# A change to a kernel

A Trainium2 kernel in raw Bass. Each change is traced through the code before it is run; then its result is given, and at the end why.

## The inputs

From the reference program:

~~~python
kernel_name = 'mk_seq_postln_d1_jaxref_r8_e3c83c'
~~~

The reference program's inputs, by name, type and shape:

~~~text
L0_attn_hidden_states: float32 [8, 512, 256]
L0_attn_W_qkvz: float32 [256, 12288]
L0_attn_W_ba: float32 [256, 64]
L0_attn_conv_weight: float32 [8192, 4]
L0_attn_A_log: float32 [32]
L0_attn_dt_bias: float32 [32]
L0_attn_norm_weight: float32 [128]
L0_attn_W_out: float32 [4096, 256]
L0_ffn_W_up: float32 [1024, 256]
L0_ffn_W_gate: float32 [1024, 256]
L0_ffn_W_down: float32 [256, 1024]
~~~

## The kernel

This version passes the check below. Parts that the changes do not touch are left out, as marked.

~~~python
import numpy as np
import concourse.bass as bass
from concourse import mybir
from contextlib import ExitStack
B, S, H = 8, 512, 256
NK, R, D = 16, 2, 128
NV = NK * R
KT = H // 128
C = 128
NC = S // C
NB = B * NC
NU = NC * R
# ... lines 13 to 17 left out
LEVELS = 6
E = 1024
ET = E // 128
ESC = 256.0
KINDS = 3
SMALL = NC * KINDS * R
HSC = 16.0
EPS, LN_EPS, TERN_EPS = 1e-6, 1e-5, 1e-8
f32, f32r, f16, bf16, u16 = mybir.dt.float32, mybir.dt.float32r, mybir.dt.float16, mybir.dt.bfloat16, mybir.dt.uint16
ALU, ACT, AX = mybir.AluOpType, mybir.ActivationFunctionType, mybir.AxisListType
ds = bass.ds
class Signal:
    def __init__(self, nc, ctx, name, per=1):
        self.sem, self.per = ctx.enter_context(nc.semaphore(name)), per
    def at(self, it, n):
        return it * self.per + n
    def wait(self, engine, it, n):
        if isinstance(it, int) and not 0 <= it < ITS:
            return False
        engine.wait_ge(self.sem, self.at(it, n))
        return True
def build(nc, io):
    with ExitStack() as ctx:
        def sb(name, shape, dt=f32):
            return ctx.enter_context(nc.sbuf_tensor(name, shape, dt))
# ... lines 43 to 48 left out
        with ExitStack() as attention:
            def sa(name, shape, dt=f32):
                return attention.enter_context(nc.sbuf_tensor(name, shape, dt))
# ... lines 52 to 64 left out
def gates(nc, io, m):
    x_dram, w_dram = m["x_dram"], m["w_dram"]
    yacc, ident, wout_dram, vec, cw, rowv, rows_dram = (m[k] for k in ("yacc", "ident", "wout_dram", "vec", "cw", "rowv", "rows_dram"))
    with ExitStack() as ctx:
        def sb(name, shape, dt=f32):
            return ctx.enter_context(nc.sbuf_tensor(name, shape, dt))
        def signal(name, per=1):
            return Signal(nc, ctx, name, per)
# ... lines 73 to 133 left out
        def _(sp):
# ... lines 135 to 141 left out
            def store(b):
# ... lines 143 to 145 left out
            def load_w(f):
# ... lines 147 to 184 left out
        def _(pe):
            pe.wait_ge(consts_in.sem, LOADED)
            def project(b, p):
# ... lines 188 to 239 left out
        def _(ve):
            links = [0]
            def link(ins):
                links[0] += 1
                ins.then_inc(chain.sem, 1)
                ve.wait_ge(chain.sem, links[0])
# ... lines 246 to 316 left out
def delta_rule(nc, io, m):
# ... lines 318 to 320 left out
    with ExitStack() as ctx:
        def sb(name, shape, dt=f32):
            return ctx.enter_context(nc.sbuf_tensor(name, shape, dt))
        def signal(name, per=1):
            return Signal(nc, ctx, name, per)
# ... lines 326 to 335 left out
        small = [sb(f"small{p}", [128, NC, KINDS, R]) for p in range(2)]
# ... lines 337 to 340 left out
        convs = sb("conv", [128, 4, S])
        conv = [convs[:, c, :] for c in range(4)]
        fones = sb("fones", [128, 128])
        fsum = sb("fsum", [128, 3])
        fscale = sb("fscale", [128, 3])
        fhalf = sb("fhalf", [128, 2, 3])
# ... lines 347 to 358 left out
        vt = [home[:, 1, :].rearrange("p (n h d) -> p n h d", n=NC, h=R), sb("vt1", [128, NC, R, D])]
        zs = [home[:, 2, :].rearrange("p (n h d) -> p n h d", n=NC, h=R), sb("zs1", [128, NC, R, D])]
        kw = [sb(f"kw{p}", [128, NC, R, D]) for p in range(2)]
        a32 = sb("a32", [128, NU, C])
# ... lines 363 to 368 left out
        u32 = [sb(f"u32{p}", [128, NU, C]) for p in range(2)]
        attn = [sb(f"attn{p}", [128, NU, C]) for p in range(2)]
# ... lines 371 to 380 left out
        ps = [ctx.enter_context(nc.psum_tensor(f"ps{i}", [128, 512], f32)) for i in range(8)]
# ... lines 382 to 386 left out
        ff_bank = ps[6]
# ... lines 388 to 418 left out
        turn_mm, squares, eps_in, rnorm, keys_copied = signal("turn_mm", 4), signal("squares", 2), signal("eps_in"), signal("rnorm"), signal("keys_copied")
        rk_out, rk_in, kf_ready = signal("rk_out", 16), signal("rk_in", 16), signal("kf_ready")
        qsum_ready = signal("qsum_ready")
        kq_ready, vt_ready, kw_ready = signal("kq_ready"), signal("vt_ready", 2), signal("kw_ready", 2)
        gram_mm, row_masked, decay_ready, attn_ready, sys_ready, sys_diag, sys_rounded = (
            signal(n, 2) for n in ("gram_mm", "row_masked", "decay_ready", "attn_ready", "sys_ready", "sys_diag", "sys_rounded"))
        u_first, t_first_mm, p_mm, p_ready, t_mm, u_mm = signal("u_first", 2), signal("t_first_mm", 2), signal("p_mm", LEVELS), signal("p_ready", LEVELS), signal("t_mm", LEVELS), signal("u_mm", LEVELS)
        u_ready, t_ready, t_first_ready = signal("u_ready", LEVELS), signal("t_ready", LEVELS), signal("t_first_ready", 2)
        low_ready, resid_mm, resid_ready, fix_mm, inv_ready = (signal(n, 2) for n in ("low_ready", "resid_mm", "resid_ready", "fix_mm", "inv_ready"))
        ks_mm, qs_mm, res_ready, y_mm, y_ready, upd_mm, intra_mm, qe_ready, st_ready, o_ready = (
            signal(*a) for a in (("ks_mm", 3), ("qs_mm", 3), ("res_ready", 4), ("y_mm", 4), ("y_ready", 4), ("upd_mm", 3),
                                 ("intra_mm", 4), ("qe_ready", 3), ("st_ready", 3), ("o_ready", 4)))
        gated, o_squares, o_eps, o_rnorm, o_normed, o_turn_mm, xt_ready, out_mm, added = (
            signal(n, 2) for n in ("gated", "o_squares", "o_eps", "o_rnorm", "o_normed", "o_turn_mm", "xt_ready", "out_mm", "added"))
        xt_low = signal("xt_low", 2)
# ... lines 434 to 443 stand in the diff
        NCONST = 3
        MADE = 3
        def at(offset, *names):
            return [(offset, *name) for name in names]
        g0, g1 = 0, 1
# ... lines 449 to 483 stand in the diff
        def steps(engine, **parts):
            def step(s, p):
                for offset, stage, *n in ORDER:
                    if stage in parts and not (isinstance(s, int) and not 0 <= s + offset < ITS):
                        parts[stage](s + offset, (p + offset) % 2, *n)
            for s in range(-FAR, LOOP[0]):
                step(s, s % 2)
            with engine.Fori(LOOP[0] // 2, LOOP[1] // 2) as j:
                step(2 * j, 0)
                step(2 * j + 1, 1)
            for s in range(LOOP[1], ITS - NEAR):
                step(s, s % 2)
        @block.sync
        def _(sp):
# ... lines 498 to 501 left out
            def load_w(a, p, _):
                proj_mm.wait(sp, a - 1, 4)
                sp.dma_start(w_dst[:, :, 0:S], w_dram[ds(a // B, 1)].rearrange("a p q n -> p (a q) n")[:, :, 0:S]).then_inc(w_in.sem, 16)
            def load_wz(a, p, _):
                z_mm.wait(sp, a - 1, 2)
                sp.dma_start(w_dst[:, :, S:WCOL], w_dram[ds(a // B, 1)].rearrange("a p q n -> p (a q) n")[:, :, S:WCOL]).then_inc(wz_in.sem, 16)
            def load_x(a, p, _):
# ... lines 509 to 511 left out
            def load_raw(a, p, _):
                ws_low.wait(sp, a - 1, 1)
                sp.dma_start(wraw[:, :, :], w_columns(io, ds((a + AHEAD * B) % ITS, 1))).then_inc(wraw_in.sem, 16)
            def store_split(a, p, _):
# ... lines 516 to 519 left out
            def load_rows(a, p, _):
# ... lines 521 to 523 left out
            def store_norm(a, p, _):
                sp.wait_ge(rnorm.sem, rnorm.at(a, 1))
                rk_in.wait(sp, a - 1, 16)
                sp.dma_start(rk_dram[0].rearrange("(i n) -> i n", n=NC), rn[:, :]).then_inc(rk_out.sem, 16)
            def load_norm(a, p, _):
# ... lines 529 to 531 left out
            def load_wout(b, p, _):
                out_mm.wait(sp, b - 2, 2)
                sp.dma_start(wo[p][:, :, :, :].bitcast(f32), wout_dram[ds(b // B, 1)].rearrange("a p w h n -> p (a w) h n")).then_inc(wo_in[p].sem, 16)
            def ff_load(a, p, q):
# ... lines 536 to 546 left out
                sp.dma_start(FF_RAW[q].rearrange("p (k n) -> p k n", k=k), src.rearrange("(k p) n -> p k n", p=128)).then_inc(ff_in[q].sem, 16)
            steps(sp, ff_load=ff_load, load_w=load_w, load_wz=load_wz, load_x=load_x, load_raw=load_raw, store_split=store_split, load_rows=load_rows, store_norm=store_norm, load_norm=load_norm, load_wout=load_wout)
        @block.tensor
        def _(pe):
            pe.wait_ge(made.sem, made.at(0, MADE))
            PASSES = [(k, pw, px) for k in range(KT) for pw, px in ((0, 0), (0, 1), (1, 0))]
            def project(a, p, c):
# ... lines 554 to 560 left out
                if c == V0:
                    vt_ready.wait(pe, a - 1, 2) or tapped.wait(pe, a, convolved(K))
                if c == V1:
                    tapped.wait(pe, a, convolved(Q))
# ... lines 565 to 568 left out
            def project_z(a, p, g):
                if g == 0:
                    pe.wait_ge(wz_in.sem, wz_in.at(a, 16))
                if g == g0:
                    squares.wait(pe, a, 2)
# ... lines 574 to 582 left out
            def turn(a, p, c):
# ... lines 584 to 596 left out
            def gram(a, p, g):
# ... lines 598 to 608 left out
            def t_first(a, p, g):
# ... lines 610 to 616 left out
            def p_product(a, p, l):
# ... lines 618 to 623 left out
                last.then_inc(p_mm.sem, 1)
            def t_product(a, p, l):
# ... lines 626 to 630 left out
                last.then_inc(t_mm.sem, 1)
            def u_product(a, p, l):
                for u in range(NU):
                    last = nc.tensor.matmul(packed_unit(u_bank, u), pl[l][:, u, :], half_unit(u16_, u, l, 1), start=True, stop=True)
                last.then_inc(u_mm.sem, 1)
            def resid_product(a, p, g):
                pe.wait_ge(t_ready.sem, t_ready.at(a, LEVELS))
                pe.wait_ge(u_ready.sem, u_ready.at(a, LEVELS))
                pe.wait_ge(low_ready.sem, low_ready.at(a, g + 1))
# ... lines 640 to 643 left out
                last.then_inc(resid_mm.sem, 1)
            def fix_product(a, p, g):
# ... lines 646 to 649 left out
                last.then_inc(fix_mm.sem, 1)
            def keys_state(b, p, n):
                pe.wait_ge(st_ready.sem, st_ready.at(b, n))
                pe.wait_ge(y_ready.sem, y_ready.at(b, n))
                nc.tensor.matmul(ks_at, kq[p][:, n, 0, :], st[:, :, :], start=True, stop=True).then_inc(ks_mm.sem, 1)
            def queries_state(b, p, n):
                pe.wait_ge(st_ready.sem, st_ready.at(b, n))
                pe.wait_ge(o_ready.sem, o_ready.at(b, n))
                nc.tensor.matmul(qs_at, kq[p][:, n, 1, :], st[:, :, :], start=True, stop=True).then_inc(qs_mm.sem, 1)
            def y(b, p, n):
# ... lines 660 to 666 left out
                last.then_inc(y_mm.sem, 1)
# ... lines 668 to 678 left out
            def intra_product(b, p, n):
# ... lines 680 to 688 left out
                last.then_inc(intra_mm.sem, 1)
            def o_turn(b, p, g):
                pe.wait_ge(o_normed.sem, o_normed.at(b, g + 1))
                if g == g0:
                    keys_copied.wait(pe, b + 2, 1) or added.wait(pe, b - 1, 2) or vt_ready.wait(pe, b + 1, 1)
                if g == g1:
                    attn_ready.wait(pe, b + 2, 2) or added.wait(pe, b, 1)
# ... lines 696 to 698 left out
            def out_product(b, p, g):
# ... lines 700 to 702 left out
                if g == g0:
                    xt_low.wait(pe, b, 1)
                if g == g1:
                    vt_ready.wait(pe, b + 2, 1) or xt_low.wait(pe, b, 2)
                passes = [(h, px, pw) for h in range(R) for px, pw in ((0, 0), (0, 1), (1, 0))]
                for i in range(2):
                    for j, (h, px, pw) in enumerate(passes):
                        last = nc.tensor.matmul(out_bank[g][:, i * H:(i + 1) * H], xt[:, px, unit(2 * g + i, h), :], wo[p][:, pw, h, :],
                                                start=(j == 0), stop=(j == len(passes) - 1))
                last.then_inc(out_mm.sem, 1)
            def ff_total(a, p, q):
# ... lines 714 to 720 stand in the diff
            steps(pe, ff_total=ff_total, project=project, project_z=project_z, turn=turn, gram=gram,
                  t_first=t_first, p_mm=p_product, t_mm=t_product, u_mm=u_product, resid_mm=resid_product, fix_mm=fix_product,
                  ks_mm=keys_state, qs_mm=queries_state, y=y, update_mm=update_product, intra_mm=intra_product, o_turn=o_turn,
                  out_mm=out_product)
        @block.scalar
        def _(act):
            act.wait_ge(made.sem, made.at(0, MADE))
            def tap(a, p, c):
                if c == K:
                    act.wait_ge(cw_ready.sem, cw_ready.at(a, 1))
                act.wait_ge(proj_mm.sem, proj_mm.at(a, c + 1))
                if c == Q:
                    silued.wait(act, a - 1, Q + 1)
                elif c == K:
# ... lines 735 to 739 left out
            def silu(a, p, c):
                act.wait_ge(tapped.sem, tapped.at(a, convolved(c)))
                if c == Q:
                    qs_mm.wait(act, a - 2, 3)
                    nc.scalar.activation(kq[p][:, :, 1, :], conv[c][:, :].rearrange("p (n c) -> p n c", n=NC), ACT.Silu).then_inc(silued.sem, 1)
                else:
                    nc.scalar.activation(conv[c][:, :], conv[c][:, :], ACT.Silu).then_inc(silued.sem, 1)
# ... lines 747 to 751 left out
            def norm_squares(a, p, c):
                if c == K:
                    rnorm.wait(act, a - 1, 1)
# ... lines 755 to 760 left out
                last.then_inc(squares.sem, 1)
            def key_tokens(a, p, _):
                act.wait_ge(turn_mm.sem, turn_mm.at(a, 1))
                kw_ready.wait(act, a - 1, 2)
                nc.scalar.activation(tokn[:, :, :], four(turn_bank[K]), ACT.Copy).then_inc(keys_copied.sem, 1)
            def values(a, p, h):
                act.wait_ge(turn_mm.sem, turn_mm.at(a, h + 3))
                res_ready.wait(act, a - 2, NC)
                nc.scalar.activation(vt[p][:, :, h, :], four(turn_bank[V0 + h]), ACT.Copy).then_inc(vt_ready.sem, 1)
            def decay(a, p, g):
# ... lines 771 to 776 left out
            def rounded(a, p, g):
                act.wait_ge(sys_diag.sem, sys_diag.at(a, g + 1))
                resid_mm.wait(act, a - 1, 2)
                nc.scalar.activation(group(a16, g), group(a32, g), ACT.Copy).then_inc(sys_rounded.sem, 1)
            def t_first_copy(a, p, g):
# ... lines 782 to 785 left out
            def t_copy(a, p, l):
                act.wait_ge(t_mm.sem, t_mm.at(a, l + 1))
                nc.scalar.activation(halves(t16_, l, 0), packed(t_bank, l), ACT.Copy).then_inc(t_ready.sem, 1)
            def u_copy(a, p, l):
                act.wait_ge(u_mm.sem, u_mm.at(a, l + 1))
                nc.scalar.activation(halves(u16_, l, 1), packed(u_bank, l), ACT.Copy).then_inc(u_ready.sem, 1)
            def y_copy(b, p, n):
                act.wait_ge(y_mm.sem, y_mm.at(b, n + 1))
                if n:
                    act.wait_ge(intra_mm.sem, intra_mm.at(b, n))
                else:
                    intra_mm.wait(act, b - 1, NC)
                nc.scalar.activation(yb[:, :, :], ks_at.rearrange("p (h d) -> p h d", h=R), ACT.Copy)\
                    .then_inc(y_ready.sem, 1)
            def q_part(b, p, n):
                act.wait_ge(qs_mm.sem, qs_mm.at(b, n))
                act.wait_ge(o_ready.sem, o_ready.at(b, n))
                for h in range(R):
                    last = nc.scalar.activation(qe[:, h, :], qs_at[:, h * D:(h + 1) * D], ACT.Copy,
                                                scale=small[p][:, n, 0, h:h + 1])
                last.then_inc(qe_ready.sem, 1)
            def o_square(b, p, g):
                act.wait_ge(gated.sem, gated.at(b, g + 1))
                for u in range(4):
                    last = nc.scalar.activation(ojunk[:, 4 * g + u, :], xo[:, 2 * g + u // R, u % R, :], ACT.Square,
                                                scale=float(D) ** -0.5, accum_out=rs[:, 4 * g + u:4 * g + u + 1])
                last.then_inc(o_squares.sem, 1)
            def x_copy(b, p, g):
# ... lines 814 to 820 stand in the diff
            nc.vector.tensor_copy(ident16[:, :], ident[:, :]).then_inc(made.sem, 1)
            nc.vector.memset(qeps[:, :], EPS * D * EPS).then_inc(made.sem, 1)
            nc.vector.tensor_scalar(ident_esc[:, :], ident[:, :], ESC, None, ALU.mult).then_inc(made.sem, 1)
            ve.wait_ge(consts_in.sem, consts_in.at(0, 16 * NCONST))
            ve.wait_ge(made.sem, made.at(0, MADE))
            ve.wait_ge(preset.sem, preset.at(0, LEVELS))
            nc.vector.memset(fones[:, :], 1.0).then_inc(ff_ones.sem, 1)
            def convolve(a, p, c, back):
# ... lines 829 to 832 left out
                nc.vector.scalar_tensor_tensor(
                    out=conv[c][:, back:S], in0=proj_bank[c][:, 0:S - back],
                    scalar=cws[p][:, c * TAPS + 3 - back:c * TAPS + 4 - back], in1=conv[c][:, back:S],
                    op0=ALU.mult, op1=ALU.add).then_inc(tapped.sem, 1)
            def keys(a, p, _):
                ve.wait_ge(rk_in.sem, rk_in.at(a, 16))
                ve.wait_ge(silued.sem, silued.at(a, 1))
                ks_mm.wait(ve, a - 2, 3)
                nc.vector.tensor_tensor(kq[p][:, :, 0, :], conv[K][:, :].rearrange("p (n c) -> p n c", n=NC),
                                        rk[:, :].rearrange("p (c n) -> p n c", n=NC), ALU.mult).then_inc(kq_ready.sem, 1)
# ... lines 843 to 846 left out
            def system(a, p, g):
                ve.wait_ge(decay_ready.sem, decay_ready.at(a, g + 1))
                ve.wait_ge(gram_mm.sem, gram_mm.at(a, g + 1))
                low_ready.wait(ve, a - 1, g + 1)
                by_decay(a32, g, 0).then_inc(sys_ready.sem, 1)
            def attention(a, p, g):
                intra_mm.wait(ve, a - 2, NC)
                by_decay(attn[p], g, 1).then_inc(attn_ready.sem, 1)
            def first(a, p, g):
                ve.wait_ge(sys_rounded.sem, sys_rounded.at(a, g + 1))
                inv_ready.wait(ve, a - 1, g + 1)
                nc.vector.tensor_tensor(group(u16_, g), group(a16, g),
                                        mask2[:, None, :].broadcast_to([128, 4, C]), ALU.mult).then_inc(u_first.sem, 1)
            def t_first_copy(a, p, g):
# ... lines 861 to 864 left out
            def factor(a, p, l):
                ve.wait_ge(p_mm.sem, p_mm.at(a, l + 1))
# ... lines 867 to 870 left out
            def resid(a, p, g):
                ve.wait_ge(resid_mm.sem, resid_mm.at(a, g + 1))
                nc.vector.scalar_tensor_tensor(out=group(e16, g), in0=four(resid_bank[g]), scalar=ESC,
                                               in1=ident_esc[:, None, :].broadcast_to([128, 4, C]),
                                               op0=ALU.mult, op1=ALU.add).then_inc(resid_ready.sem, 1)
            def fix(a, p, g):
                ve.wait_ge(fix_mm.sem, fix_mm.at(a, g + 1))
                y_mm.wait(ve, a - 2, NC)
                nc.vector.scalar_tensor_tensor(out=group(u32[p], g), in0=four(fix_bank[g]), scalar=1.0 / ESC,
                                               in1=group(u16_, g), op0=ALU.mult, op1=ALU.add).then_inc(inv_ready.sem, 1)
            def residual(b, p, n):
                if n == 0:
                    ve.wait_ge(vt_ready.sem, vt_ready.at(b, 2))
                    y_mm.wait(ve, b - 1, NC)
                    nc.vector.tensor_scalar(res[:, :, :], vt[p][:, 0, :, :], -1.0, None, ALU.mult).then_inc(res_ready.sem, 1)
                    return
                ve.wait_ge(ks_mm.sem, ks_mm.at(b, n))
# ... lines 888 to 892 left out
            def state(b, p, n):
                ve.wait_ge(upd_mm.sem, upd_mm.at(b, n + 1))
                if n == 0:
                    qs_mm.wait(ve, b - 1, 3)
# ... lines 897 to 905 left out
            def output(b, p, n):
                ve.wait_ge(intra_mm.sem, intra_mm.at(b, n + 1))
# ... lines 908 to 910 left out
                else:
                    ve.wait_ge(qe_ready.sem, qe_ready.at(b, n))
                    nc.vector.tensor_tensor(xo[:, n, :, :], qe[:, :, :], qs_at.rearrange("p (h d) -> p h d", h=R),
                                            ALU.add).then_inc(o_ready.sem, 1)
            def x_low(b, p, g):
                ve.wait_ge(xt_ready.sem, xt_ready.at(b, g + 1))
                out_mm.wait(ve, b - 1, g + 1)
                nc.vector.tensor_tensor(group(xt[:, 1, :, :], g), four(o_turn_bank[g]), group(xt[:, 0, :, :], g), ALU.subtract)\
                    .then_inc(xt_low.sem, 1)
            def add(b, p, g):
                ve.wait_ge(out_mm.sem, out_mm.at(b, g + 1))
                y = yacc[:, ds((b % B) * NC + 2 * g, 2), :]
# ... lines 923 to 955 stand in the diff
                    nc.vector.tensor_copy(m["fs"][:, 0:1], fscale[:, 1:2])
                    link(nc.vector.tensor_scalar(fsud[:, :], fscale[:, 1:2], HSC, None, ALU.mult))
# ... lines 958 to 964 stand in the diff
            pool.wait_ge(made.sem, made.at(0, 1))
            for q in range(LEVELS):
                nc.gpsimd.tensor_copy(pl[q][:, :, :], ident[:, None, :].broadcast_to([128, NU, C])).then_inc(preset.sem, 1)
            def taps(a, p, _):
                tapped.wait(pool, a - 2, 12)
                decay_ready.wait(pool, a - 2, 2)
                pool.sem_inc(passed[1].sem, 1)
                nc.gpsimd.tensor_copy(gcol[p][:, :], rowv[:, ds(a, 1), :].rearrange("p a n -> p (a n)"))
                nc.gpsimd.tensor_copy(cws[p][:, :], cw[:, ds(a // B, 1), :].rearrange("p a n -> p (a n)")).then_inc(cw_ready.sem, 1)
            def factors(a, p, _):
# ... lines 975 to 980 left out
            def rnorms(a, p, c):
                pool.wait_ge(squares.sem, squares.at(a, c + 1))
# ... lines 983 to 989 left out
                nc.gpsimd.tensor_tensor(ssqe[:, :], ssq[:, K, :], expo_eps[:, 1, :], ALU.add).then_inc(eps_in.sem, 1)
                pool.wait_ge(eps_in.sem, eps_in.at(a, 1))
                nc.gpsimd.tensor_tensor(rn[:, :], ssqe[:, :], expo_eps[:, 0, :], ALU.pow).then_inc(rnorm.sem, 1)
            def weighted_keys(a, p, _):
                pool.wait_ge(keys_copied.sem, keys_copied.at(a, 1))
                pool.wait_ge(rnorm.sem, rnorm.at(a, 1))
# ... lines 996 to 1005 left out
            def mask_row(a, p, g):
# ... lines 1007 to 1010 left out
            def diagonal(a, p, g):
# ... lines 1012 to 1015 left out
            def low_part(a, p, g):
                pool.wait_ge(sys_rounded.sem, sys_rounded.at(a, g + 1))
                resid_mm.wait(pool, a - 1, 2)
                nc.gpsimd.tensor_tensor(group(a_low, g), group(a32, g), group(a16, g), ALU.subtract).then_inc(low_ready.sem, 1)
            def split(a, p, _):
# ... lines 1021 to 1026 left out
            def gate(b, p, g):
# ... lines 1028 to 1030 left out
                nc.gpsimd.tensor_tensor(x, x, zs[p][:, 2 * g:2 * g + 2, :, :], ALU.mult).then_inc(gated.sem, 1)
            def o_rnorms(b, p, g):
# ... lines 1033 to 1035 left out
                nc.gpsimd.tensor_tensor(rse[:, 4 * g:4 * g + 4].rearrange("p (n h) -> p n h", h=R),
                                        rs[:, 4 * g:4 * g + 4].rearrange("p (n h) -> p n h", h=R),
                                        qsum[:, ds(b, 1), 2 * g:2 * g + 2].rearrange("p a n -> p (a n)")[:, :, None].broadcast_to([128, 2, R]),
                                        ALU.add)\
                    .then_inc(o_eps.sem, 1)
                pool.wait_ge(o_eps.sem, o_eps.at(b, g + 1))
                nc.gpsimd.tensor_tensor(rr[:, 4 * g:4 * g + 4], rse[:, 4 * g:4 * g + 4], expo_eps[:, 0, :], ALU.pow)\
                    .then_inc(o_rnorm.sem, 1)
            def o_norm(b, p, g):
                pool.wait_ge(o_rnorm.sem, o_rnorm.at(b, g + 1))
# ... lines 1046 to 1052 stand in the diff
        def sb(name, shape, dt=f32):
            return ctx.enter_context(nc.sbuf_tensor(name, shape, dt))
        def signal(name, per=1):
            return Signal(nc, ctx, "f_" + name, per)
        def pair(name, per=1):
            return [signal(f"{name}{w}", per) for w in range(2)]
        flat = m["home"][:, :, :].bitcast(f16).rearrange("p q n -> p (q n)")
        wug = flat[:, 0:2 * KT * E].rearrange("p (w k n) -> p w k n", w=2, k=KT)
        wdn = flat[:, 2 * KT * E:].rearrange("p (t h) -> p t h", t=ET)
        expo_eps = sb("fexpo_eps", [128, 5, NC])
        mean = sb("fmean", [128, 2, NC])
# ... lines 1064 to 1066 left out
        rstd = sb("frstd", [128, 2, NC])
        junk = sb("fjunk", [128, 2 * NC, H], bf16)
# ... lines 1069 to 1080 left out
        consts_in = signal("consts_in", 16)
        meaned, means, centred, vars_ready, eps_in, rstd_ready, normed = (
            pair(n) for n in ("meaned", "means", "centred", "vars", "eps", "rstd", "normed"))
        turn_mm, turned, turned_low, up_mm, gate_mm, silued, prod_ready, hid_high, hid_low, down_mm, y_ready = (
            signal(*a) for a in (("turn_mm", 2), ("turned", 2), ("turned_low", 2), ("up_mm", ET), ("gate_mm", ET), ("silued", ET),
                                 ("prod", ET), ("hid_high", ET), ("hid_low", ET), ("down_mm", NC), ("y", 2)))
        stored = pair("stored", 16)
        block = ctx.enter_context(nc.Block())
        LAST = B - 1
        def pre(*names):
            return [("pre", *name) for name in names]
        def mid(*names):
# ... lines 1093 to 1127 stand in the diff
            else:
                sig.wait(engine, i - 1, ET + t - 1)
        @block.sync
        def _(sp):
            sp.dma_start(expo_eps[:, :, :], io["expo_eps"]).then_inc(consts_in.sem, 16)
            def store(i, p, _):
                sp.wait_ge(normed[1].sem, normed[1].at(i, 1))
                sp.dma_start(io["out"].rearrange("(i n p) h -> i p n h", n=NC, p=128)[ds(i, 1)]
                             .rearrange("i p n h -> p (i n) h"), ob[p][:, :, :]).then_inc(stored[p].sem, 16)
            steps(sp, store=store)
# ... lines 1138 to 1140 left out
        def _(pe):
            def turn(i, p, k):
                if k == 0:
                    pe.wait_ge(normed[0].sem, normed[0].at(i, 1))
                turned_low.wait(pe, i - 1, k + 1)
# ... lines 1146 to 1148 left out
            def project(bank, which, t, p):
# ... lines 1150 to 1154 left out
            def up_product(i, p, t):
                if t == 0:
                    pe.wait_ge(turned_low.sem, turned_low.at(i, KT))
                two_tiles_ago(silued, pe, i, t)
                project(pu[t % 2], 0, t, p).then_inc(up_mm.sem, 1)
            def gate_product(i, p, t):
                two_tiles_ago(prod_ready, pe, i, t)
                project(pv[t % 2], 1, t, p).then_inc(gate_mm.sem, 1)
# ... lines 1163 to 1174 left out
        def _(act):
            def squares(i, p, w):
                act.wait_ge(centred[w].sem, centred[w].at(i, 1))
                for n in range(NC):
                    last = nc.scalar.activation(junk[:, w * NC + n, :], centre[w][:, n, :], ACT.Square, scale=float(H) ** -0.5,
                                                accum_out=var[:, w, n:n + 1])
                last.then_inc(vars_ready[w].sem, 1)
            def turned_high(i, p, k):
# ... lines 1183 to 1185 left out
                nc.scalar.activation(xnT[p][:, 0, k, :], pt[k][:, :], ACT.Copy).then_inc(turned.sem, 1)
            def silu(i, p, t):
# ... lines 1188 to 1197 left out
        def _(pool):
            pool.wait_ge(consts_in.sem, 16)
            def deviation(i, p, w):
                pool.wait_ge(vars_ready[w].sem, vars_ready[w].at(i, 1))
                nc.gpsimd.tensor_tensor(vare[:, w, :], var[:, w, :], expo_eps[:, 4, :], ALU.add).then_inc(eps_in[w].sem, 1)
                pool.wait_ge(eps_in[w].sem, eps_in[w].at(i, 1))
                nc.gpsimd.tensor_tensor(rstd[:, w, :], vare[:, w, :], expo_eps[:, 0, :], ALU.pow).then_inc(rstd_ready[w].sem, 1)
            def low_part(i, p, t):
# ... lines 1206 to 1211 left out
        def _(ve):
            def mean_out(i, p, w):
# ... lines 1214 to 1216 left out
                nc.vector.tensor_reduce(mean[:, w, :], src, AX.X, ALU.add).then_inc(meaned[w].sem, 1)
# ... lines 1218 to 1223 left out
            def norm(i, p, w):
# ... lines 1225 to 1292 left out
~~~

## The check

Each version is built for the chip and then run in the instruction-level simulator with its race detector on. The run must end, and the outputs must be finite and agree with the reference within bounds. A version can fail by a data race, a semaphore race, a deadlock, NaN or inf, wrong values, a read of memory that it has not written, or a refusal by the build. The simulator fills memory that was never written with NaN and refuses most reads of bytes that still belong to an earlier tile. The race detector takes semaphore waits and drains, with what follows from them, as order. Queue order serves between TensorE's matmuls and transposes, except in the row-tile case below; on another engine it does not order a compute instruction's write after an earlier compute instruction's read, whatever the distance. It also counts as data races, when nothing orders them, two engines on one PSUM bank and 32-partition quadrant, reads included; two matmuls from different row tiles of one tiling mode into one bank and quadrant; and two Pool instructions in which different Q7 cores both read or both write the same 16 partitions, the cores being counted from each operand's start partition. A wait on an engine's compute instruction covers its earlier compute instructions. Most reads of SBUF or PSUM bytes last written under another tensor's name are refused, padding included.

## Change 1, to the kernel above

~~~diff
--- before.py
+++ after.py
@@ -434,10 +434,13 @@
         passed = [signal(f"passed{i}") for i in range(2)]
         ff_ones, ff_in = signal("ff_ones"), [signal(f"ff_in{q}", 16) for q in range(3)]
         ff_sums, ff_totals, ff_chain, ff_tern = signal("ff_sums"), signal("ff_totals"), signal("ff_chain"), signal("ff_tern")
+        ff_halved, ff_less = signal("ff_halved"), signal("ff_less")
         FF_RAW = (decays[:, :, :, :].rearrange("p w u c -> p (w u c)"), vec[:, :, :].rearrange("p a n -> p (a n)")[:, 0:KT * E],
                   convs[:, :, :].rearrange("p c s -> p (c s)"))
         FF_FLAT = home[:, :, :].bitcast(f16).rearrange("p q n -> p (q n)")
         FF_OUT = [FF_FLAT[:, i * KT * E:(i + 1) * KT * E] for i in (2, 0, 1)]
+        below = a32[:, :, :].rearrange("p u c -> p (u c)").bitcast(bf16)
+        fjunk = u32[0][:, :, :].rearrange("p u c -> p (u c)").bitcast(bf16)
         def ends(a):
             return isinstance(a, int) and a == ITS - 1
         block = ctx.enter_context(nc.Block())
@@ -449,35 +452,36 @@
         K, Q, V0, V1 = range(4)
         ORDER = (
             at(0, ("ff_load", 0)) + at(1, ("taps", 0)) + at(0, ("t_first", g0), ("diagonal", g1), ("rounded", g1), ("u_first", g1), ("z", g1))
-            + at(-2, ("o_norm", g1)) + at(1, ("tap", K)) + at(-1, ("state", 0), ("ff_abs", 2), ("ff_total", 2)) + at(0, ("t_first", g1),
+            + at(-2, ("o_norm", g1)) + at(1, ("tap", K)) + at(-1, ("state", 0), ("ff_halves", 1), ("ff_abs", 2)) + at(0, ("t_first", g1),
                ("t_first_copy", 1)) + at(-1, ("ks_mm", 1)) + at(-2, ("o_turn", g1)) + at(0, ("t_first_copy", 0), ("p_mm", 0)) + at(1, ("conv", K, 1))
             + at(-1, ("out", 0)) + at(0, ("p", 0)) + at(-2, ("x_copy", g1), ("x_low", g1)) + at(1, ("project", Q)) + at(0, ("t_mm", 0), ("silu", V0),
-               ("silu", V1)) + at(-1, ("qs_mm", 1)) + at(0, ("turn", V0)) + at(-1, ("residual", 1)) + at(1, ("tap", Q)) + at(-1, ("y", 1))
-            + at(0, ("t_copy", 0), ("small", 0), ("ff_load", 1), ("vt", 0), ("u_mm", 0)) + at(1, ("conv", Q, 1)) + at(-1, ("y_copy", 1))
-            + at(0, ("p_mm", 1)) + at(-1, ("q_part", 1)) + at(1, ("conv", K, 2)) + at(0, ("p", 1), ("u_copy", 0)) + at(-2, ("out_mm", g1))
-            + at(-1, ("load_wout", 0)) + at(1, ("conv", Q, 2)) + at(0, ("t_mm", 1), ("rnorm", Q), ("t_copy", 1)) + at(-1, ("update_mm", 1))
-            + at(1, ("mask_row", g0), ("conv", K, 3)) + at(-1, ("state", 1), ("ff_tern", 0), ("intra_mm", 1)) + at(0, ("p_mm", 2), ("u_mm", 1),
-               ("turn", V1), ("low", g0), ("p", 2)) + at(-1, ("ks_mm", 2)) + at(1, ("silu", K)) + at(-1, ("out", 1)) + at(0, ("u_copy", 1),
-               ("t_mm", 2), ("vt", 1), ("ff_load", 2)) + at(1, ("split", 0), ("store_split", 0)) + at(2, ("load_raw", 0)) + at(0, ("u_mm", 2))
-            + at(-1, ("qs_mm", 2)) + at(0, ("kw", 0), ("t_copy", 2), ("u_copy", 2)) + at(-1, ("residual", 2), ("y", 2)) + at(0, ("p_mm", 3))
-            + at(-1, ("gate", g0)) + at(1, ("conv", Q, 3)) + at(-1, ("o_square", g0), ("o_rnorm", g0)) + at(-2, ("added", g1))
-            + at(1, ("project", V0)) + at(0, ("p", 3)) + at(-1, ("y_copy", 2)) + at(0, ("t_mm", 3)) + at(1, ("turn", K)) + at(-1, ("q_part", 2))
-            + at(0, ("t_copy", 3)) + at(-1, ("update_mm", 2)) + at(0, ("u_mm", 3)) + at(-1, ("o_norm", g0), ("state", 2), ("ff_tern", 1))
-            + at(1, ("squares", K)) + at(0, ("p_mm", 4)) + at(1, ("tap", V0)) + at(0, ("p", 4)) + at(1, ("project", V1)) + at(-1, ("ks_mm", 3))
-            + at(0, ("u_copy", 3)) + at(1, ("key_tokens", 0)) + at(0, ("t_mm", 4)) + at(-1, ("o_turn", g0)) + at(1, ("tap", V1))
-            + at(0, ("t_copy", 4)) + at(-1, ("x_copy", g0), ("intra_mm", 2)) + at(0, ("u_mm", 4)) + at(1, ("conv", V0, 1)) + at(-1, ("residual", 3))
-            + at(1, ("conv", V1, 1), ("rnorm", K), ("store_norm", 0), ("load_norm", 0)) + at(2, ("load_w", 0)) + at(0, ("low", g1), ("u_copy", 4),
-               ("ff_abs", 0), ("p_mm", 5)) + at(-1, ("y", 3), ("out", 2)) + at(0, ("p", 5)) + at(-1, ("qs_mm", 3)) + at(0, ("t_mm", 5))
-            + at(-1, ("y_copy", 3), ("x_low", g0)) + at(0, ("u_mm", 5)) + at(1, ("silu", Q), ("conv", V0, 2)) + at(-1, ("q_part", 3))
-            + at(1, ("conv", V1, 2), ("conv", V0, 3)) + at(-1, ("out_mm", g0)) + at(1, ("conv", V1, 3)) + at(0, ("u_copy", 5))
-            + at(1, ("mask_row", g1), ("keys", 0)) + at(0, ("t_copy", 5), ("ff_abs", 1), ("ff_total", 0), ("ff_total", 1)) + at(-1, ("intra_mm", 3))
-            + at(0, ("resid_mm", g0)) + at(1, ("turn", Q)) + at(-1, ("added", g0), ("out", 3), ("ff_tern", 2)) + at(0, ("resid_mm", g1))
-            + at(1, ("gram", g0)) + at(-1, ("gate", g1)) + at(1, ("gram", g1)) + at(0, ("resid", g0)) + at(1, ("decay", g0), ("squares", Q),
-               ("decay", g1)) + at(2, ("load_rows", 0)) + at(1, ("system", g0)) + at(0, ("resid", g1), ("fix_mm", g0)) + at(1, ("attn", g0))
-            + at(0, ("residual", 0)) + at(1, ("project_z", g0)) + at(0, ("fix_mm", g1), ("fix", g0)) + at(1, ("project_z", g1))
-            + at(2, ("load_wz", 0)) + at(3, ("load_x", 0)) + at(0, ("fix", g1)) + at(1, ("diagonal", g0)) + at(-1, ("o_square", g1))
-            + at(1, ("system", g1)) + at(-1, ("o_rnorm", g1)) + at(0, ("y", 0)) + at(1, ("attn", g1), ("z", g0), ("rounded", g0))
-            + at(2, ("project", K)) + at(0, ("y_copy", 0)) + at(1, ("u_first", g0)) + at(0, ("update_mm", 0), ("intra_mm", 0))
+               ("silu", V1)) + at(-1, ("qs_mm", 1)) + at(0, ("turn", V0)) + at(-1, ("residual", 1), ("ff_tern", 0), ("ff_below", 1), ("ff_total", 2))
+            + at(1, ("tap", Q)) + at(-1, ("y", 1)) + at(0, ("t_copy", 0), ("small", 0), ("ff_load", 1), ("vt", 0), ("u_mm", 0))
+            + at(1, ("conv", Q, 1)) + at(-1, ("y_copy", 1)) + at(0, ("p_mm", 1)) + at(-1, ("q_part", 1)) + at(1, ("conv", K, 2)) + at(0, ("p", 1),
+               ("u_copy", 0)) + at(-2, ("out_mm", g1)) + at(-1, ("load_wout", 0)) + at(1, ("conv", Q, 2)) + at(0, ("t_mm", 1), ("rnorm", Q),
+               ("t_copy", 1)) + at(-1, ("update_mm", 1)) + at(1, ("mask_row", g0), ("conv", K, 3)) + at(-1, ("state", 1), ("intra_mm", 1))
+            + at(0, ("p_mm", 2), ("u_mm", 1), ("turn", V1), ("low", g0), ("p", 2)) + at(-1, ("ks_mm", 2)) + at(1, ("silu", K)) + at(-1, ("out", 1))
+            + at(0, ("u_copy", 1), ("t_mm", 2), ("vt", 1), ("ff_load", 2)) + at(1, ("split", 0), ("store_split", 0)) + at(2, ("load_raw", 0))
+            + at(0, ("u_mm", 2)) + at(-1, ("qs_mm", 2)) + at(0, ("kw", 0), ("t_copy", 2), ("u_copy", 2)) + at(-1, ("residual", 2), ("ff_tern", 1),
+               ("ff_halves", 2), ("ff_below", 2), ("y", 2)) + at(0, ("p_mm", 3)) + at(-1, ("gate", g0)) + at(1, ("conv", Q, 3))
+            + at(-1, ("o_square", g0), ("o_rnorm", g0)) + at(-2, ("added", g1)) + at(1, ("project", V0)) + at(0, ("p", 3)) + at(-1, ("y_copy", 2))
+            + at(0, ("t_mm", 3)) + at(1, ("turn", K)) + at(-1, ("q_part", 2)) + at(0, ("t_copy", 3)) + at(-1, ("update_mm", 2)) + at(0, ("u_mm", 3))
+            + at(-1, ("o_norm", g0), ("state", 2)) + at(1, ("squares", K)) + at(0, ("p_mm", 4)) + at(1, ("tap", V0)) + at(0, ("p", 4))
+            + at(1, ("project", V1)) + at(-1, ("ks_mm", 3)) + at(0, ("u_copy", 3)) + at(1, ("key_tokens", 0)) + at(0, ("t_mm", 4))
+            + at(-1, ("o_turn", g0)) + at(1, ("tap", V1)) + at(0, ("t_copy", 4)) + at(-1, ("x_copy", g0), ("intra_mm", 2)) + at(0, ("u_mm", 4))
+            + at(1, ("conv", V0, 1)) + at(-1, ("residual", 3), ("ff_tern", 2)) + at(1, ("conv", V1, 1), ("rnorm", K), ("store_norm", 0),
+               ("load_norm", 0)) + at(2, ("load_w", 0)) + at(0, ("low", g1), ("u_copy", 4), ("p_mm", 5)) + at(-1, ("y", 3), ("out", 2))
+            + at(0, ("p", 5)) + at(-1, ("qs_mm", 3)) + at(0, ("t_mm", 5)) + at(-1, ("y_copy", 3), ("x_low", g0)) + at(0, ("u_mm", 5))
+            + at(1, ("silu", Q), ("conv", V0, 2)) + at(-1, ("q_part", 3)) + at(1, ("conv", V1, 2), ("conv", V0, 3)) + at(-1, ("out_mm", g0))
+            + at(1, ("conv", V1, 3)) + at(0, ("u_copy", 5)) + at(1, ("mask_row", g1), ("keys", 0)) + at(0, ("t_copy", 5), ("ff_abs", 0),
+               ("ff_total", 0), ("ff_abs", 1)) + at(-1, ("intra_mm", 3)) + at(0, ("resid_mm", g0)) + at(1, ("turn", Q)) + at(-1, ("added", g0),
+               ("out", 3)) + at(0, ("resid_mm", g1)) + at(1, ("gram", g0)) + at(-1, ("gate", g1)) + at(1, ("gram", g1)) + at(0, ("resid", g0))
+            + at(1, ("decay", g0), ("squares", Q), ("decay", g1)) + at(2, ("load_rows", 0)) + at(1, ("system", g0)) + at(0, ("resid", g1),
+               ("fix_mm", g0)) + at(1, ("attn", g0)) + at(0, ("residual", 0)) + at(1, ("project_z", g0)) + at(0, ("fix_mm", g1), ("fix", g0))
+            + at(1, ("project_z", g1)) + at(2, ("load_wz", 0)) + at(3, ("load_x", 0)) + at(0, ("fix", g1), ("ff_halves", 0), ("ff_below", 0))
+            + at(1, ("diagonal", g0)) + at(-1, ("o_square", g1)) + at(1, ("system", g1)) + at(-1, ("o_rnorm", g1)) + at(0, ("y", 0), ("ff_total", 1))
+            + at(1, ("attn", g1), ("z", g0), ("rounded", g0)) + at(2, ("project", K)) + at(0, ("y_copy", 0)) + at(1, ("u_first", g0))
+            + at(0, ("update_mm", 0), ("intra_mm", 0))
         )
         FAR, NEAR = max(o for o, *_ in ORDER), min(o for o, *_ in ORDER)
         LOOP = 2 * ((3 - NEAR) // 2), 2 * ((ITS - FAR) // 2)
@@ -714,7 +718,9 @@
                 if not ends(a):
                     return
                 pe.wait_ge(ff_sums.sem, q + 1)
-                if q == 0:
+                if q:
+                    pe.wait_ge(ff_halved.sem, q)
+                else:
                     pe.wait_ge(ff_ones.sem, 1)
                     pe.wait_ge(z_ready.sem, z_ready.at(a, 2))
                 nc.tensor.matmul(ff_bank[:, q:q + 1], fones[:, :], fsum[:, q:q + 1], start=True, stop=True).then_inc(ff_totals.sem, 1)
@@ -814,7 +820,15 @@
                 out_mm.wait(act, b - 1, g + 1)
                 act.wait_ge(o_turn_mm.sem, o_turn_mm.at(b, g + 1))
                 nc.scalar.activation(group(xt[:, 0, :, :], g), four(o_turn_bank[g]), ACT.Copy).then_inc(xt_ready.sem, 1)
-            steps(act, tap=tap, silu=silu, z=z, squares=norm_squares, key_tokens=key_tokens, vt=values, decay=decay,
+            def ff_abs(a, p, q):
+                if not ends(a):
+                    return
+                y_mm.wait(act, a - 1, NC)
+                act.wait_ge(ff_in[q].sem, 16)
+                if q:
+                    act.wait_ge(ff_sums.sem, q)
+                nc.scalar.activation(fjunk, FF_RAW[q], ACT.Abs, accum_out=fsum[:, q:q + 1]).then_inc(ff_sums.sem, 1)
+            steps(act, ff_abs=ff_abs, tap=tap, silu=silu, z=z, squares=norm_squares, key_tokens=key_tokens, vt=values, decay=decay,
                   rounded=rounded, t_first_copy=t_first_copy, t_copy=t_copy, u_copy=u_copy, y_copy=y_copy, q_part=q_part, o_square=o_square, x_copy=x_copy)
         @block.vector
         def _(ve):
@@ -923,33 +937,30 @@
                 added.wait(ve, b - 1, 2)
                 nc.vector.tensor_tensor(y, y, out_bank[g][:, :].rearrange("p (n h) -> p n h", n=2), ALU.add)\
                     .then_inc(added.sem, 1)
-            def ff_abs(a, p, q):
-                if not ends(a):
-                    return
-                ve.wait_ge(ff_in[q].sem, 16)
-                nc.vector.tensor_reduce(fsum[:, q:q + 1], FF_RAW[q], AX.X, ALU.add, apply_absolute_value=True).then_inc(ff_sums.sem, 1)
             links = [0]
             def link(ins):
                 links[0] += 1
                 ins.then_inc(ff_chain.sem, 1)
                 ve.wait_ge(ff_chain.sem, links[0])
+            def ff_halves(a, p, q):
+                if not ends(a):
+                    return
+                col = slice(q, q + 1)
+                ve.wait_ge(ff_totals.sem, q + 1)
+                link(nc.vector.tensor_scalar(fscale[:, col], ff_bank[:, col], 1.0 / (E * H), TERN_EPS, ALU.mult, ALU.add))
+                nc.vector.tensor_scalar(fhalf[:, 0, col], fscale[:, col], 0.5, None, ALU.mult)
+                nc.vector.tensor_scalar(fhalf[:, 1, col], fscale[:, col], -0.5, None, ALU.mult).then_inc(ff_halved.sem, 1)
             def ff_ternary(a, p, q):
                 if not ends(a):
                     return
-                col = slice(q, q + 1)
-                below = a32[:, :, :].rearrange("p u c -> p (u c)").bitcast(bf16)
-                ve.wait_ge(ff_totals.sem, q + 1)
-                low_ready.wait(ve, a, 2)
+                ve.wait_ge(ff_less.sem, q + 1)
+                ve.wait_ge(ff_halved.sem, q + 1)
                 if q == 0:
                     qs_mm.wait(ve, a - 1, 3)
                     ks_mm.wait(ve, a - 1, 3)
                     res_ready.wait(ve, a - 1, NC)
                     gated.wait(ve, a - 1, 2)
-                link(nc.vector.tensor_scalar(fscale[:, col], ff_bank[:, col], 1.0 / (E * H), TERN_EPS, ALU.mult, ALU.add))
-                nc.vector.tensor_scalar(fhalf[:, 0, col], fscale[:, col], 0.5, None, ALU.mult)
-                link(nc.vector.tensor_scalar(fhalf[:, 1, col], fscale[:, col], -0.5, None, ALU.mult))
-                link(nc.vector.tensor_scalar(below, FF_RAW[q], fhalf[:, 1, col], None, ALU.is_lt))
-                nc.vector.scalar_tensor_tensor(out=FF_OUT[q], in0=FF_RAW[q], scalar=fhalf[:, 0, col], in1=below, op0=ALU.is_gt,
+                nc.vector.scalar_tensor_tensor(out=FF_OUT[q], in0=FF_RAW[q], scalar=fhalf[:, 0, q:q + 1], in1=below, op0=ALU.is_gt,
                                                op1=ALU.subtract).then_inc(ff_tern.sem, 1)
                 ve.wait_ge(ff_tern.sem, q + 1)
                 if q == 2:
@@ -958,7 +969,7 @@
                     nc.vector.reciprocal(m["fs"][:, 2:3], fsud[:, :])
                     link(nc.vector.tensor_tensor(fscale[:, 0:1], fscale[:, 0:1], fscale[:, 2:3], ALU.mult))
                     link(nc.vector.tensor_tensor(m["fs"][:, 1:2], fscale[:, 0:1], fsud[:, :], ALU.mult))
-            steps(ve, ff_abs=ff_abs, ff_tern=ff_ternary, conv=convolve, keys=keys, system=system, attn=attention, u_first=first, t_first_copy=t_first_copy, p=factor,
+            steps(ve, ff_halves=ff_halves, ff_tern=ff_ternary, conv=convolve, keys=keys, system=system, attn=attention, u_first=first, t_first_copy=t_first_copy, p=factor,
                   resid=resid, fix=fix, residual=residual, state=state, out=output, x_low=x_low, added=add)
         @block.gpsimd
         def _(pool):
@@ -1046,7 +1057,16 @@
                 x = xo[:, 2 * g:2 * g + 2, :, :].rearrange("p n h d -> p (n h) d")
                 nc.gpsimd.tensor_tensor(x, x, rr[:, 4 * g:4 * g + 4, None].broadcast_to([128, 4, D]), ALU.mult)\
                     .then_inc(o_normed.sem, 1)
-            steps(pool, split=split, taps=taps, small=factors, rnorm=rnorms, kw=weighted_keys, mask_row=mask_row, diagonal=diagonal, low=low_part, gate=gate, o_rnorm=o_rnorms, o_norm=o_norm)
+            def ff_below(a, p, q):
+                if not ends(a):
+                    return
+                pool.wait_ge(ff_in[q].sem, 16)
+                pool.wait_ge(ff_halved.sem, q + 1)
+                low_ready.wait(pool, a, 2)
+                if q:
+                    pool.wait_ge(ff_tern.sem, q)
+                nc.gpsimd.tensor_scalar(below, FF_RAW[q], fhalf[:, 1, q:q + 1], None, ALU.is_lt).then_inc(ff_less.sem, 1)
+            steps(pool, ff_below=ff_below, split=split, taps=taps, small=factors, rnorm=rnorms, kw=weighted_keys, mask_row=mask_row, diagonal=diagonal, low=low_part, gate=gate, o_rnorm=o_rnorms, o_norm=o_norm)
 def feed_forward(nc, io, m):
     yacc, ident, scale = m["yacc"], m["ident"], m["fs"]
     with ExitStack() as ctx:
@@ -1093,35 +1113,28 @@
             return [("mid", *name) for name in names]
         def post(*names):
             return [("post", *name) for name in names]
+        def late(*names):
+            return [("late", *name) for name in names]
         beside = (
-            pre(("mean", 0), ("squares", 0)),
-            post(("down", 0)) + pre(("rstd", 0)),
-            post(("down", 1), ("y", 0)),
-            post(("down", 2)),
-            post(("down", 3), ("y", 1)) + pre(("norm", 0)),
-            pre(("turn", 0), ("turned", 0), ("turned_low", 0)) + post(("mean", 1), ("squares", 1)),
-            pre(("turn", 1), ("turned", 1), ("turned_low", 1)) + post(("rstd", 1)),
-            post(("norm", 1), ("store", 0)),
+            [],
+            post(("down", 0)) + late(("mean", 1)),
+            post(("down", 1), ("y", 0)) + late(("squares", 1)),
+            post(("down", 2)) + pre(("mean", 0)) + late(("rstd", 1)),
+            post(("down", 3), ("y", 1)) + late(("norm", 1), ("store", 0)) + pre(("squares", 0), ("rstd", 0)),
+            pre(("norm", 0)),
+            pre(("turn", 0), ("turned", 0), ("turned_low", 0), ("turn", 1), ("turned", 1), ("turned_low", 1)),
+            [],
         )
         ORDER = []
         for t in range(ET):
             ORDER += mid(("up", t), ("gate", t), ("silu", t), ("prod", t)) + (mid(("high", t - 1), ("low", t - 1)) if t else []) + list(beside[t])
         ORDER += mid(("high", ET - 1), ("low", ET - 1))
         def steps(engine, **parts):
-            def step(s, p, streams=("pre", "mid", "post")):
-                at = {"mid": (s, p), "pre": (s + 1, 1 - p), "post": (s - 1, 1 - p)}
+            for s in range(-1, LAST + 3):
+                at = {"mid": s, "pre": s + 1, "post": s - 1, "late": s - 2}
                 for stream, stage, n in ORDER:
-                    if stream in streams and stage in parts:
-                        parts[stage](*at[stream], n)
-            step(-1, 1, ("pre",))
-            step(0, 0, ("pre", "mid"))
-            step(1, 1)
-            step(2, 0)
-            with engine.Fori(2, B // 2) as j:
-                step(2 * j - 1, 1)
-                step(2 * j, 0)
-            step(LAST, 1, ("mid", "post"))
-            step(LAST + 1, 0, ("post",))
+                    if stage in parts and 0 <= at[stream] <= LAST:
+                        parts[stage](at[stream], at[stream] % 2, n)
         def two_tiles_ago(sig, engine, i, t):
             if t >= 2:
                 engine.wait_ge(sig.sem, sig.at(i, t - 1))
~~~

### Trace

1. The diff in its own order:
 - Signals `ff_halved` and `ff_less` are added, with views `below` (`a32` as bf16) and `fjunk` (`u32[0]` as bf16).
 - `ORDER` of the delta rule: only `ff_*` stages are moved or added.
 - `ff_total` (PE, `ps[6]`) waits on `ff_halved` for q=1,2.
 - `ff_abs` moves from Vector to Scalar as an `Abs` with `accum_out`.
 - Vector gets `ff_halves`; `ff_ternary` keeps the final compare and loses its `low_ready` wait.
 - Pool gets `ff_below`, writing `below`.
 - `feed_forward`: a `late` stream at s-2, new `beside`, and `steps` unrolled without `Fori`.

2. Shapes. `a32` and `u32[0]` hold 8*128 = 1024 fp32, so each view has 2048 bf16. `FF_RAW[q]` has KT*E = 2*1024 = 2048 elements. All three agree. No SBUF tensor is added.

3. Does `fjunk` overwrite live data? The code pairs a with p, and the final iteration ITS-1 takes p=1 if ITS is even, which the B-long groups (B=8) imply. `u32[0]` then belongs to iteration ITS-2. Its writer is `fix`, its reader the PE product `y`; `y_mm.wait(act, a - 1, NC)` waits for all four of those products, and they follow `fix`. The next `fix` writes `u32[1]`. Junk is never read. The three junk writes follow one another through `act.wait_ge(ff_sums.sem, q)`. Closed.

4. Is the sum legal and equal? The Trainium skill's ScalarE page ("Activation tables") says the accumulator adds the fp32 results, so bf16 output does not round the sum. The page on ScalarE lists abs among the filler functions in the sets. `fsum[:, q:q+1]` is fp32, as for `o_square`. The function is exact, so only summation order changes.

5. Does anything clash in `ps[6]`? Sequence: `ff_total` 0 writes column 0 after `z_ready` (a,2); `ff_halves` 0 reads it after `ff_totals` ≥ 1, linked, and increments `ff_halved` to 1 afterward; `ff_total` 1 waits `ff_halved` ≥ 1. Likewise 2 waits for 2. PE writes and Vector reads alternate. The start flag on column 1 clears bits, not data, and column 0 was already read. As for other tenants of the bank, the old version held these totals from the same `ff_total` 0 place until `ff_tern` 2 late in step ITS; the new reads end at `ff_halves` 2, earlier in that step. The window lies inside the old one.

6. Who else touches `a32` when Pool writes `below`? Readers for a=ITS-1 are `diagonal`, `rounded` and `low_part`. `low_ready.wait(pool, a, 2)` covers the Pool reads, and `low_part` itself waited on `sys_rounded`, covering Scalar. No `system` for ITS exists. Before q=1, `pool.wait_ge(ff_tern.sem, 1)` waits for the Vector read of the former `below`. Vector reads after `ff_less` ≥ q+1. The bytes are written under `a32`, and read under `a32`. The removed `low_ready` wait is thus carried by Pool.

7. Pool operands: `FF_RAW[q]`, `fhalf[:, 1, q:q+1]` and `below` are all SBUF, start at partition 0, with a [128,1] fp32 scalar. No PSUM, and each core keeps its own 16 partitions. Nothing printed refuses the op.

8. Does `ff_ternary` see written data? `FF_RAW` was awaited through `ff_in[q]` on Pool, then `ff_less`. `fhalf[:, 0]` is issued before the instruction that increments `ff_halved`, and a wait covers earlier ones. Output regions are zs[0], kq[0] and vt[0] of ITS-2; the q=0 waits on `gated`, `ks_mm`, `qs_mm` and `res_ready` for a-1 stay.

9. Deadlock, by hand for the end. Step ITS-1: Scalar sums 0 (`ff_sums`=1), PE total 0, Scalar sums 1 (=2), Vector halves 0 (`ff_halved`=1), Pool below 0 (`ff_less`=1), PE total 1 after `y` 0 (`ff_totals`=2). Step ITS: Vector halves 1 (=2), Scalar sums 2 (=3), Vector tern 0 (`ff_tern`=1), Pool below 1 (`ff_less`=2), PE total 2 (=3), Vector tern 1, halves 2, Pool below 2, and tern 2 after `residual` 3. Every wait names a stage placed earlier in `ORDER`. `ff_chain` links remain in Vector's emission order, and `ff_*` never enters a `Fori` body because `ends` needs an int.

10. `feed_forward` trips: s runs -1..9 with LAST=7. At s=-1 only pre i=0; at s=0 mid 0 and pre 1; at s=2 late 0, post 1, mid 2, pre 3; at s=9 only late 7. Each stage meets each i in 0..7 once, with parity i%2 as before. The guard in `Signal.wait` drops negative iterations.

11. Feed-forward order. For w=1, mean, squares, rstd, norm and store now run in step i+2 rather than i+1; Vector `mean` 1 needs y of i from step i+1. Chain: t=1 mean, t=2 squares, t=3 rstd, t=4 norm; each engine finds its producer earlier. For w=0: t=3, 4, 4, 5, turn at t=6, mid next step. No cycle.

12. Buffers of the late stage. `centre[w]`, `var`, `mean`, `rstd` and `junk` are split by w, so delaying w=1 does not mix it with w=0, and i still finishes before i+1 starts. Could `y` 0 of i+1 at t=2 overwrite the source that `mean` 1 of i reads at t=1? Formerly norm 1 of i, with its wait on `rstd_ready`, stood between them; now it comes at t=4. The location of `y` and the source in `mean_out` lie in left-out lines. A single shared buffer would race unless a wait or drain orders `y` after that read; a per-i or per-parity home would not. No printed line shows sharing.

13. Does `mean` 0 of i+1 overwrite `centre[0]` while norm 0 of i reads it? Between them Vector's `turned_low` waits on `turned`, which waits on turn products that wait on `normed[0]`, and mean's own wait on `meaned` precedes the centring. That order survives.

14. Weighing: the riskiest new access in the printed code is `below` on Pool beside Vector reads, closed by `pool.wait_ge(ff_tern.sem, q)`. The remaining doubt is the reuse of the y storage in step 12, possible only and unseen. The forecast is that the version passes, with a data race as the alternative.

Verdict before the run: it passes the check (chance of passing: 73 in 100).

### Result

The version passed the check.

## Why change 1 passed

A near version failed with a data race:

~~~text
PsumBankConflict: PSUM bank conflict (core 0): PE WRITE(ps6) and the earlier DVE READ(ps6) both use PSUM bank 6, partitions 0-31, and nothing orders them: the earlier instruction is DVE instruction #6437 and engine PE is only synchronized with DVE instructions through #6432.
Prior Instruction I-8070 : DVE TensorScalarPtr wait:S[ff_totals]>=2 out=[dt.float32@fscale_set+1:[[3, 128], [1, 1]]] in=[dt.float32@ps6_set+1:[[512, 128], [1, 1]], 0.000003814697265625, 0.00000001] op0=AluOpType.mult reverse0=False op1=AluOpType.add reverse1=False apply_transpose=False is_tensor_scalar_addr=False is_scalar_tensor_tensor=False is_tensor_tensor_scan=False negate_second_output=False  update:S[ff_chain]++1
[cut]
~~~

From that version to this one:

~~~diff
--- before.py
+++ after.py
@@ -453,9 +453,9 @@
         ORDER = (
             at(0, ("ff_load", 0)) + at(1, ("taps", 0)) + at(0, ("t_first", g0), ("diagonal", g1), ("rounded", g1), ("u_first", g1), ("z", g1))
-            + at(-2, ("o_norm", g1)) + at(1, ("tap", K)) + at(-1, ("state", 0), ("ff_halves", 1), ("ff_abs", 2), ("ff_total", 2))
-            + at(0, ("t_first", g1), ("t_first_copy", 1)) + at(-1, ("ks_mm", 1)) + at(-2, ("o_turn", g1)) + at(0, ("t_first_copy", 0), ("p_mm", 0))
-            + at(1, ("conv", K, 1)) + at(-1, ("out", 0)) + at(0, ("p", 0)) + at(-2, ("x_copy", g1), ("x_low", g1)) + at(1, ("project", Q))
-            + at(0, ("t_mm", 0), ("silu", V0), ("silu", V1)) + at(-1, ("qs_mm", 1)) + at(0, ("turn", V0)) + at(-1, ("residual", 1), ("ff_tern", 0),
-               ("ff_below", 1)) + at(1, ("tap", Q)) + at(-1, ("y", 1)) + at(0, ("t_copy", 0), ("small", 0), ("ff_load", 1), ("vt", 0), ("u_mm", 0))
+            + at(-2, ("o_norm", g1)) + at(1, ("tap", K)) + at(-1, ("state", 0), ("ff_halves", 1), ("ff_abs", 2)) + at(0, ("t_first", g1),
+               ("t_first_copy", 1)) + at(-1, ("ks_mm", 1)) + at(-2, ("o_turn", g1)) + at(0, ("t_first_copy", 0), ("p_mm", 0)) + at(1, ("conv", K, 1))
+            + at(-1, ("out", 0)) + at(0, ("p", 0)) + at(-2, ("x_copy", g1), ("x_low", g1)) + at(1, ("project", Q)) + at(0, ("t_mm", 0), ("silu", V0),
+               ("silu", V1)) + at(-1, ("qs_mm", 1)) + at(0, ("turn", V0)) + at(-1, ("residual", 1), ("ff_tern", 0), ("ff_below", 1), ("ff_total", 2))
+            + at(1, ("tap", Q)) + at(-1, ("y", 1)) + at(0, ("t_copy", 0), ("small", 0), ("ff_load", 1), ("vt", 0), ("u_mm", 0))
             + at(1, ("conv", Q, 1)) + at(-1, ("y_copy", 1)) + at(0, ("p_mm", 1)) + at(-1, ("q_part", 1)) + at(1, ("conv", K, 2)) + at(0, ("p", 1),
                ("u_copy", 0)) + at(-2, ("out_mm", g1)) + at(-1, ("load_wout", 0)) + at(1, ("conv", Q, 2)) + at(0, ("t_mm", 1), ("rnorm", Q),
@@ -475,12 +475,12 @@
             + at(1, ("silu", Q), ("conv", V0, 2)) + at(-1, ("q_part", 3)) + at(1, ("conv", V1, 2), ("conv", V0, 3)) + at(-1, ("out_mm", g0))
             + at(1, ("conv", V1, 3)) + at(0, ("u_copy", 5)) + at(1, ("mask_row", g1), ("keys", 0)) + at(0, ("t_copy", 5), ("ff_abs", 0),
-               ("ff_total", 0), ("ff_abs", 1), ("ff_total", 1)) + at(-1, ("intra_mm", 3)) + at(0, ("resid_mm", g0)) + at(1, ("turn", Q))
-            + at(-1, ("added", g0), ("out", 3)) + at(0, ("resid_mm", g1)) + at(1, ("gram", g0)) + at(-1, ("gate", g1)) + at(1, ("gram", g1))
-            + at(0, ("resid", g0)) + at(1, ("decay", g0), ("squares", Q), ("decay", g1)) + at(2, ("load_rows", 0)) + at(1, ("system", g0))
-            + at(0, ("resid", g1), ("fix_mm", g0)) + at(1, ("attn", g0)) + at(0, ("residual", 0)) + at(1, ("project_z", g0)) + at(0, ("fix_mm", g1),
-               ("fix", g0)) + at(1, ("project_z", g1)) + at(2, ("load_wz", 0)) + at(3, ("load_x", 0)) + at(0, ("fix", g1), ("ff_halves", 0),
-               ("ff_below", 0)) + at(1, ("diagonal", g0)) + at(-1, ("o_square", g1)) + at(1, ("system", g1)) + at(-1, ("o_rnorm", g1))
-            + at(0, ("y", 0)) + at(1, ("attn", g1), ("z", g0), ("rounded", g0)) + at(2, ("project", K)) + at(0, ("y_copy", 0))
-            + at(1, ("u_first", g0)) + at(0, ("update_mm", 0), ("intra_mm", 0))
+               ("ff_total", 0), ("ff_abs", 1)) + at(-1, ("intra_mm", 3)) + at(0, ("resid_mm", g0)) + at(1, ("turn", Q)) + at(-1, ("added", g0),
+               ("out", 3)) + at(0, ("resid_mm", g1)) + at(1, ("gram", g0)) + at(-1, ("gate", g1)) + at(1, ("gram", g1)) + at(0, ("resid", g0))
+            + at(1, ("decay", g0), ("squares", Q), ("decay", g1)) + at(2, ("load_rows", 0)) + at(1, ("system", g0)) + at(0, ("resid", g1),
+               ("fix_mm", g0)) + at(1, ("attn", g0)) + at(0, ("residual", 0)) + at(1, ("project_z", g0)) + at(0, ("fix_mm", g1), ("fix", g0))
+            + at(1, ("project_z", g1)) + at(2, ("load_wz", 0)) + at(3, ("load_x", 0)) + at(0, ("fix", g1), ("ff_halves", 0), ("ff_below", 0))
+            + at(1, ("diagonal", g0)) + at(-1, ("o_square", g1)) + at(1, ("system", g1)) + at(-1, ("o_rnorm", g1)) + at(0, ("y", 0), ("ff_total", 1))
+            + at(1, ("attn", g1), ("z", g0), ("rounded", g0)) + at(2, ("project", K)) + at(0, ("y_copy", 0)) + at(1, ("u_first", g0))
+            + at(0, ("update_mm", 0), ("intra_mm", 0))
         )
         FAR, NEAR = max(o for o, *_ in ORDER), min(o for o, *_ in ORDER)
@@ -719,5 +719,7 @@
                     return
                 pe.wait_ge(ff_sums.sem, q + 1)
-                if q == 0:
+                if q:
+                    pe.wait_ge(ff_halved.sem, q)
+                else:
                     pe.wait_ge(ff_ones.sem, 1)
                     pe.wait_ge(z_ready.sem, z_ready.at(a, 2))
~~~

The easiest place to break is PSUM bank 6, `ff_bank = ps[6]`. The three `ff_total` matmuls write neighbouring columns of it, while Vector's `ff_halves` reads it between them.

Disjoint columns do not separate the two engines. The PSUM page of the Trainium skill and the checker both count by bank and 32-partition quadrant, reads included.

The line that keeps it right is `pe.wait_ge(ff_halved.sem, q)` for q of 1 and 2. `ff_halved` is incremented by the second `fhalf` write, which follows the linked read of `ff_bank[:, col]`. So total 1 starts after read 0, and total 2 after read 1.

For q of 1 and 2 the near version waited only on `ff_sums`, which Scalar increments, so nothing tied PE to Vector's reads. Its message names the Vector read of `ps6_set+1` with `wait:S[ff_totals]>=2`, which is `ff_halves` 1. The PE write is not printed; it is likely `ff_total` 2, which stood right after `ff_abs` 2.

The wait also needs the new place of `("ff_total", 1)`, after `ff_halves` 0. In its old place it would have held `resid_mm` and `fix_mm` on PE behind a stage that follows `fix`, a cycle (not run).

On a chip. No chip run of this version is shown, and a pass in the simulator leaves that open.

The trace in hindsight. The forecast was right. Step 5 decided it: it names the bank, both engines and the `ff_halved` values 1 and 2, and has the writes and reads alternate, which is the fault of the near version. Step 9 supports it by placing `ff_total` 1 after `ff_halves` 0.



Step 14 ranks `below` on Pool as the riskiest new access; the near run shows that bank 6 was at least as exposed. Steps 12 and 13 rest partly on left-out lines of the feed-forward part, and step 8 takes `kq[0]` as the first part of `home` from an unprinted line. The pass settles for the simulator the doubt of step 12: no race was reported on the `y` storage.

To carry over. When a change splits a PSUM read from later matmuls into other columns of the same bank, check that each later matmul is ordered after that read by a wait on the reading engine, or by what follows from other waits and drains, and that its place in the queue comes after what that reader needs from the tensor engine.
